# A change to a kernel

A Trainium2 kernel in raw Bass. Each change is traced through the code before it is run; then its result is given, and at the end why.

## The inputs

From the reference program:

~~~python
kernel_name = 'mk_vit_tower_postln_d1_tok_img768_r4_c78f6d'
~~~

The reference program's inputs, by name, type and shape:

~~~text
x: float32 [64, 3, 112, 112]
L0_tok_w0: float32 [12, 3, 3, 3]
L0_tok_s0: float32 [12]
L0_tok_b0: float32 [12]
L0_tok_wdw: float32 [588, 1, 3, 3]
L0_tok_sdw: float32 [588]
L0_tok_bdw: float32 [588]
L0_tok_wpw: float32 [588, 12, 1, 1]
L0_tok_spw: float32 [588]
L0_tok_bpw: float32 [588]
L0_tok_w1: float32 [48, 12, 4, 4]
L0_tok_s1: float32 [48]
L0_tok_b1: float32 [48]
L0_tok_w2: float32 [48, 48, 2, 2]
L0_tok_s2: float32 [48]
L0_tok_b2: float32 [48]
L0_tok_w3: float32 [192, 48, 2, 2]
L0_tok_s3: float32 [192]
L0_tok_b3: float32 [192]
L0_attn_W_qkv: float32 [192, 576]
L0_attn_b_qkv: float32 [576]
L0_attn_W_proj: float32 [192, 192]
L0_attn_b_proj: float32 [192]
L0_attn_W_gp: float32 [192, 49]
L0_attn_alpha: float32 []
L0_ffn_phi: float32 [4, 256, 192]
L0_ffn_w1: float32 [4, 192, 768]
L0_ffn_b1: float32 [4, 768]
L0_ffn_w2: float32 [4, 768, 192]
L0_ffn_b2: float32 [4, 192]
~~~

## The kernel

This version passes the check below. Parts that the changes do not touch are left out, as marked.

~~~python
from contextlib import ExitStack
import numpy as np
import concourse.bass as bass
from concourse import mybir
F32 = mybir.dt.float32
F32R = mybir.dt.float32r
ALU = mybir.AluOpType
ACT = mybir.ActivationFunctionType
AX_X = mybir.AxisListType.X
P = 128
IMAGES, CIN, SIDE = 64, 3, 112
GRID = 7
RS = SIDE // GRID
CH = 12
CB = P // RS
CR = CH - CB
REGIONS = GRID * GRID
HALF = IMAGES // 2
E = 192
EH = E // 2
C2 = 48
TOKENS = GRID * GRID
HALO = RS + 2
KX = CIN * HALO
KLO = 64
KS = KLO + KX
XW = SIDE + 2
GW = RS + 2
LAST_STEP = REGIONS + 2
NREG = HALF * RS
Q = RS // 4
SLOT = 64
TW = 441 + REGIONS + 588 + REGIONS
NP = GRID * CH * GRID
GROUPS = ((0, 4), (4, 7))
def strided_at(step):
    found = [(gy, 0) for gy in range(GRID) if step == GRID * gy + 7]
    return found + [(gy, 1) for gy in range(GRID) if step == min(GRID * gy + 10, LAST_STEP)]
# ... lines 39 to 49 left out
O_DW, O_BDW, O_PW, O_BPW = 0, 441, 490, 1078
TURN = (0, 1, 2)
def conv_phase(nc, a, XT, Y1, ident):
    x = a["x"]
    with ExitStack() as ctx:
        def sb(name, shape, dt=F32):
            return ctx.enter_context(nc.sbuf_tensor(name, shape, dt))
        def sem(name):
            return ctx.enter_context(nc.semaphore(name))
        space = Y1[:, :, :].rearrange("p j d -> p (j d)")
        X = sb("X", [KS, 2, HALF, XW])
        XS = sb("XS", [KS, 2, 2, HALF, HALO], F32R)
        XR = (slice(0, KX), slice(KLO, KS))
        G = sb("G", [P, 2, HALF, 3, RS])
        GQ = sb("GQ", [P, GRID + 1, 3 * NREG])
        DQ = sb("DQ", [P, 2, 3 * NREG])
        D0 = sb("D0", [P, 3, NREG])
        D = (D0, space[:, 4480:6016].rearrange("p (t n) -> p t n", t=3))
        H1 = space[:, 0:3584].rearrange("p (q b x) -> p q b x", q=4, b=HALF)
        H2 = space[:, 3584:4480].rearrange("p (h b x) -> p h b x", h=2, b=HALF)
        WD = sb("WD", [P, 2, 3, 3, 32])
        MD = sb("MD", [P, 3, 3, 3, RS])
        W0 = sb("W0", [KS, 2, 3, P], F32R)
        W0B = sb("W0B", [KS, 2, 3, P], F32R)
        WP = sb("WP", [P, 2, 7, 32])
# ... lines 75 to 77 left out
        TAB = sb("TAB", [P, 3, O_BDW])
        TBD = sb("TBD", [P, 3, REGIONS])
        TQ = sb("TQ", [P, 3, NP])
        TQB = sb("TQB", [P, 2, REGIONS])
# ... lines 82 to 89 left out
        SEL = space[0:C2, 4480:5632].rearrange("p (s n) -> p s n", n=P)
# ... lines 91 to 108 left out
        ps = ctx.enter_context(nc.psum_tensor("ps", [P, 8, 512], F32))
# ... lines 110 to 114 left out
        CST_MASKS, CST_DONE = 21, 27
        SCALED = 46
        COPIED = SCALED + 1 + 15 + 2 + 2 + 4 + 7
        TRANSPOSED = COPIED + 6
        PREP_DONE = TRANSPOSED + 3
        HALVES = ((0, NP // 2), (NP // 2, NP))
        BANKS = bank_sets()
# ... lines 122 to 150 left out
        NPAR = 24
        def wait(eng, s, n):
            if n > 0:
                eng.wait_ge(s, n)
        def strided_banks(gy, k):
            base = BANKS["c1", (gy, k)]
            return (base, base + 1, base + 2, 6 if base else 7)
        def residual(g, t):
            return GQ[:, g + 1, :].rearrange("p (b t x) -> p t b x", t=3, x=RS)[:, t]
# ... lines 160 to 179 left out
            def move_residual(r):
                gy, g = r // GRID, r % GRID
                sp.wait_ge(c0_act, 3 * (r + 1))
                if gy and g < GRID - 1:
                    sp.wait_ge(c1_mm, 2 * (gy - 1) + (1 if g + 1 < GROUPS[0][1] else 2))
                for q in range(4):
                    sp.dma_start(GQ[32 * q:32 * q + 32, g + 1, :],
                                 G[q:P:4, r % 2, :, :, :].rearrange("p b t x -> p (b t x)")).then_inc(gx[r % 2], 16)
            def move_depthwise(r):
                sp.wait_ge(dw_act, 3 * (r + 1))
                wait(sp, pw_mm, 3 * (r - 1))
                for q in range(4):
                    sp.dma_start(DQ[32 * q:32 * q + 32, r % 2, :],
                                 D[r % 2][q:P:4, :, :].rearrange("p t n -> p (t n)")).then_inc(dq[r % 2], 16)
# ... lines 194 to 211 left out
        def _(act):
            def param(dst, src):
                act.dma_start(dst, src, allow_slow_non_contiguous=True).then_inc(par, 16)
# ... lines 215 to 223 left out
            param(w1s[:, :], a["w1"].rearrange("o c a b -> o (c a b)"))
            param(w2s[:, :], a["w2"].rearrange("o c a b -> o (c a b)"))
            param(w3s[:, :, :], a["w3"].rearrange("(h o) c a b -> o h (c a b)", h=2))
            param(s123[0:C2, 0:1], a["s1"].rearrange("(c u) -> c u", u=1))
# ... lines 228 to 235 left out
            def first_gelu(r):
                act.wait_ge(c0_mm, r + 1)
                wait(act, dw_mm, r - 1)
                wait(act, gx[r % 2], 64 * (r // 2))
                for t in range(3):
                    act.activation(G[:, r % 2, :, t, :], ps[:, BANKS["c0", r] + t, :].rearrange("p (b x) -> p b x", x=RS),
                                   ACT.Gelu, bias=b0v[:, t // 2:t // 2 + 1]).then_inc(c0_act, 1)
            def depthwise_gelu(r):
                act.wait_ge(dw_mm, r + 1)
                wait(act, dq[r % 2], 64 * (r // 2))
                for t in range(3):
                    act.activation(D[r % 2][:, t, :], ps[:, BANKS["dw", r] + t, :], ACT.Gelu,
                                   bias=TBD[:, t, r:r + 1]).then_inc(dw_act, 1)
            def last_gelu(r):
                g = r % GRID
                for t in range(3):
                    act.wait_ge(pw_add, 3 * r + t + 1)
                    if g:
                        act.wait_ge(g3, 3 * r)
                    src = residual(g, t).rearrange("p b (x k) -> p k b x", k=4)
                    dst = GQ[:, g, NREG * t:NREG * t + NREG].rearrange("p (k b x) -> p k b x", k=4, b=HALF)
                    act.activation(dst, src, ACT.Gelu).then_inc(g3, 1)
            def strided_gelu(gy, k):
                lo, hi = GROUPS[k]
                act.wait_ge(c1_mm, 2 * gy + k + 1)
                for q in range(4):
                    src = ps[:, strided_banks(gy, k)[q], 0:P * (hi - lo)].rearrange("p (g b x) -> p g b x", g=hi - lo, b=HALF)
                    dst = H1[:, q, :, 4 * lo:4 * hi].rearrange("p b (g x) -> p g b x", g=hi - lo)
                    act.activation(dst, src, ACT.Gelu, bias=b1v[:, 0:1]).then_inc(c1_act, 1)
            def second_gelu(gy):
                for h in range(2):
                    act.wait_ge(c2_mm, gy + 1)
                    act.activation(H2[:, h, :, :], ps[:, 6 + h, 0:448].rearrange("p (b x) -> p b x", b=HALF),
                                   ACT.Gelu, bias=b2v[:, 0:1]).then_inc(c2_act, 1)
# ... lines 270 to 284 left out
            def step(ins):
                n[0] += 1
                ins.then_inc(cst, 1)
                pool.wait_ge(cst, n[0])
            def mark(v, pattern, base, slope):
                step(pool.affine_select(out=v, in_=v, compare_op=ALU.not_equal, fill=1.0, base=base,
                                        pattern=pattern, channel_multiplier=slope))
# ... lines 292 to 330 left out
            def step(ins, wait=True):
                n[0] += 1
                ins.then_inc(prep, 1)
                if wait:
                    dve.wait_ge(prep, n[0])
# ... lines 336 to 425 left out
            def split(r):
                gy, g = r // GRID, r % GRID
                if g == 0:
                    dve.wait_ge(x_loaded, 16 * (18 * gy + 12))
                wait(dve, c0_mm, r - 1)
                v = X[:, gy % 2, :, RS * g:RS * g + HALO]
                dve.tensor_copy(XS[:, r % 2, 0], v).then_inc(x_hi, 1)
                dve.wait_ge(x_hi, r + 1)
                dve.tensor_tensor(XS[:, r % 2, 1], v, XS[:, r % 2, 0].bitcast(F32), ALU.subtract).then_inc(x_split, 1)
            def tokens(gy):
                for o in range(2):
                    dve.wait_ge(c3_mm, 2 * gy + o + 1)
                    for h in range(2):
                        dve.tensor_scalar(XT[0:96, o, :, SLOT * h + GRID * gy:SLOT * h + GRID * gy + GRID],
                                          ps[0:96, 6 + o, 224 * h:224 * h + 224].rearrange("p (b x) -> p b x", b=HALF),
                                          b3v[:, o:o + 1], None, ALU.add).then_inc(c3_dve, 1)
# ... lines 442 to 462 left out
                def block(i, rows_, lo, n_):
                    w = WP[:, s, i, :].rearrange("p (c y) -> p c y", y=4)[:, lo:lo + n_]
                    return dve.tensor_tensor(w, rows_.unsqueeze(2).broadcast_to([P, n_, 4]),
                                             mL[:, :].unsqueeze(1).broadcast_to([P, n_, 4]), ALU.mult)
# ... lines 467 to 476 left out
            def add(r):
                dve.wait_ge(gx[r % 2], 64 * (r // 2 + 1))
                for t in range(3):
                    dve.wait_ge(pw_mm, 3 * r + t + 1)
                    v = residual(r % GRID, t)
                    dve.scalar_tensor_tensor(out=v, in0=ps[:, BANKS["pw", r] + t, :].rearrange("p (b x) -> p b x", x=RS),
                                             scalar=TQB[:, t // 2, r:r + 1], in1=v, op0=ALU.add, op1=ALU.add).then_inc(pw_add, 1)
# ... lines 484 to 577 left out
                def blocks(src, to, w, start, stop):
                    for q in range(4):
                        m, of = slice(32 * q, 32 * q + 32), 32 * ((q + to) % 4)
                        ins = mm(ps[of:of + 32, base + to, :], WP[m, r % 2, w, :], DQ[m, r % 2, NREG * src:NREG * src + NREG],
                                 start=start, stop=stop)
                    return ins
# ... lines 584 to 595 left out
                def part(kx, rest, start, stop):
                    for q in range(4):
                        for h in range(2):
                            m = 32 * ((q + (2 if rest else h)) % 4)
                            at = NREG * (2 if rest else h) + P * kx
                            w = W1[m:m + 32, 1 + h if rest else 0, kx, :]
                            ins = mm(ps[64 * h:64 * h + 64, strided_banks(gy, k)[q], 0:P * (hi - lo)], w, GQ[m:m + 32, lo:hi, at:at + P],
                                     start=start, stop=stop)
                    return ins
# ... lines 605 to 611 left out
            def second_conv(gy):
                pe.wait_ge(c1_act, 8 * (gy + 1))
                for y in range(2):
                    for kx in range(2):
                        for t in range(2):
                            for h in range(2):
                                rows = slice(64 * h, 64 * h + 64)
                                ins = mm(ps[64 * t:64 * t + 64, 6 + h, 0:448], W2[rows, y, kx, :], H1[rows, 2 * t + y, :, kx:28:2],
                                         start=(y + kx == 0), stop=(y + kx == 2))
                ins.then_inc(c2_mm, 1)
            def third_conv(gy):
                pe.wait_ge(c2_act, 2 * (gy + 1))
                for o in range(2):
                    for h in range(2):
                        for kx in range(2):
                            ins = mm(ps[0:96, 6 + o, 224 * h:224 * h + 224], W3[:, kx, o, :], H2[:, h, :, kx:14:2],
                                     start=(kx == 0), stop=(kx == 1))
                    ins.then_inc(c3_mm, 1)
# ... lines 630 to 644 left out
def attention_weights(Y1):
    space = Y1[:, :, :].rearrange("p j d -> p (j d)")
    lo = HALF * E - 6 * E - 2 * TOKENS - 2 * E
    WQ = space[0:EH + 1, lo:lo + 6 * E].rearrange("p (h n) -> p h n", h=2)
    WGP = space[0:EH, lo + 6 * E:lo + 6 * E + 2 * TOKENS].rearrange("p (h n) -> p h n", h=2)
    WPJ = space[0:EH, lo + 6 * E + 2 * TOKENS:HALF * E].rearrange("p (h n) -> p h n", h=2)
    return WQ, WGP, WPJ
def load_attention_weights(dma, a, Y1, done):
    WQ, WGP, WPJ = attention_weights(Y1)
    dma(WQ[0:EH, :, :], a["wqkv"].rearrange("(h k) n -> k h n", h=2)).then_inc(done, 16)
    dma(WQ[EH:EH + 1, 1, :], a["bqkv"].rearrange("(u n) -> u n", u=1)).then_inc(done, 16)
    dma(WGP[:, :, :], a["wgp"].rearrange("(h k) n -> k h n", h=2)).then_inc(done, 16)
    dma(WPJ[:, :, :], a["wproj"].rearrange("(h k) n -> k h n", h=2)).then_inc(done, 16)
EXPERTS, HID = 4, 768
SLOTS = 256
NS = EXPERTS * SLOTS
SCH = NS // P
LOW, HIGH = slice(0, SLOT), slice(SLOT, P)
KE = EH + 1
class FeedForwardWeights:
    def __init__(self, nc, ctx):
        def sb(name, shape, dt=F32):
            return ctx.enter_context(nc.sbuf_tensor(name, shape, dt, side="right"))
        def sem(name):
            return ctx.enter_context(nc.semaphore(name))
# ... lines 670 to 691 left out
    def columns(self, e):
        return slice(HID * e, HID * e + HID)
def attention_phase(nc, a, XT, Y1, ident, fw):
    PAIRS = HALF
    GP = 4
    STEPS = PAIRS // GP
    KG = 49
    EA = EH + 1
    RW = KG + E
    HK = ((slice(0, EH), 0), (slice(0, EA), 1))
    IMG = (slice(0, SLOT), slice(SLOT, P))
    with ExitStack() as ctx:
        def sb(name, shape, dt=F32):
            return ctx.enter_context(nc.sbuf_tensor(name, shape, dt))
        def sem(name):
            return ctx.enter_context(nc.semaphore(name))
        WQ, WGP, WPJ = attention_weights(Y1)
        WQT = sb("WQT", [EH, 3, 2, E + 1])
        GM = sb("GM", [EA, 2, E + 1])
        WR = sb("WR", [EA, 2, RW])
        RI = sb("RI", [EA, E])
        UT = sb("UT", [EA, 2, GP, P])
        VP = sb("VP", [P, 3, GP, E])
        GA = sb("GA", [P, GP, KG])
        SS = sb("SS", [P, GP, KG])
        SC = sb("SC", [P, GP, KG])
        BG = sb("BG", [P, GP, SLOT])
        GT = sb("GT", [SLOT, GP, P])
        BD = sb("BD", [P, GP, P])
        BT = sb("BT", [P, GP, P])
# ... lines 722 to 728 left out
        ps = ctx.enter_context(nc.psum_tensor("psa", [P, 8, 512], F32))
        UB, RB, SB_, GB, TB, WB, OB = 0, 2, 4, 5, 6, 7, 6
# ... lines 731 to 766 left out
        BY_DVE = 2
        def wait(eng, s, n):
            if n > 0:
                eng.wait_ge(s, n)
        def group(g):
            return slice(GP * g, GP * g + GP)
        def normalized(eng, j):
            return eng.tensor_scalar(Y1[:, j, :], Y1[:, j, :], mv[:, j, 0:1], mv[:, j, 1:2], ALU.subtract, ALU.mult)
# ... lines 775 to 838 left out
            def queries(g):
                pe.wait_ge(gm_cp, 2)
                wait(pe, u_cp, g)
                for o, n in ((0, EH), (1, EA)):
                    for rows, h in HK:
                        ins = mm(ps[0:n, UB + o, :], GM[rows, h, EH * o:EH * o + n], XT[rows, h, group(g), :], start=(h == 0), stop=(h == 1))
                ins.then_inc(u_mm, 1)
            def gates_turned(g):
                pe.wait_ge(soft1, g + 1)
                wait(pe, y_cp, g - 1)
                for k in range(GP):
                    ins = nc.tensor.transpose(ps[0:SLOT, TB, P * k:P * k + P], BG[:, k, :], ident[:, :])
                ins.then_inc(gt_mm, 1)
            def weights_turned(g):
                pe.wait_ge(soft2, g + 1)
                wait(pe, y_cp, g)
                for k in range(GP):
                    ins = nc.tensor.transpose(ps[:, WB, P * k:P * k + P], BD[:, k, :], ident[:, :])
                ins.then_inc(bt_mm, 1)
            def gates_and_values(g):
                pe.wait_ge(wr_cp, 2)
                wait(pe, vp_cp, g)
                for k in range(GP):
                    lo = RW * (k % 2)
                    for rows, h in HK:
                        ins = mm(ps[:, RB + k // 2, lo:lo + RW], XT[rows, h, GP * g + k, :], WR[rows, h, :], start=(h == 0), stop=(h == 1))
                ins.then_inc(r_mm, 1)
            def gate_products(g):
                pe.wait_ge(gt_cp, g + 1)
                wait(pe, soft2, g)
                for k in range(GP):
                    for i in range(2):
                        ins = mm(ps[IMG[i], GB, KG * k:KG * k + KG], GT[:, k, IMG[i]], GT[:, k, SLOT * i:SLOT * i + KG], start=True, stop=True)
                ins.then_inc(gg_mm, 1)
# ... lines 873 to 885 left out
            def scores(g):
                pe.wait_ge(u_cp, g + 1)
                wait(pe, ss_cp, g)
                for k in range(GP):
                    for i in range(2):
                        for rows, h in HK:
                            ins = mm(ps[IMG[i], SB_, KG * k:KG * k + KG], UT[rows, h, k, IMG[i]],
                                     XT[rows, h, GP * g + k, SLOT * i:SLOT * i + KG], start=(h == 0), stop=(h == 1))
                ins.then_inc(s_mm, 1)
            def phi_turned():
                pe.wait_ge(fw.phi_in, 16 * 3)
                pe.wait_ge(u_cp, STEPS)
                pe.wait_ge(vp_cp, STEPS)
                for k in range(2):
                    for c in range(SCH):
                        ins = nc.tensor.transpose(ps[:, 2 * k + c // 4, P * (c % 4):P * (c % 4) + P], fw.PH[:, c, P * k:P * k + P], ident[:, :])
                ins.then_inc(fw.phi_mm, 1)
# ... lines 903 to 930 left out
            def queries_out(g):
                act.wait_ge(u_mm, g + 1)
                wait(act, s_mm, g)
                act.activation(UT[0:EH, 0, :, :], ps[0:EH, UB, :].rearrange("p (k n) -> p k n", k=GP), ACT.Copy)
                act.activation(UT[:, 1, :, :], ps[0:EA, UB + 1, :].rearrange("p (k n) -> p k n", k=GP), ACT.Copy).then_inc(u_cp, 1)
            def gate_gelu(g):
                act.wait_ge(r_mm, g + 1)
                wait(act, soft1, g)
                v = ps[:, RB:RB + 2, 0:2 * RW].rearrange("p b (k n) -> p b k n", k=2)[:, :, :, 0:KG]
                act.activation(GA[:, :, :].rearrange("p (b k) n -> p b k n", b=2), v, ACT.Gelu).then_inc(glu, 1)
            def values_out(g):
                wait(act, o_mm, g - 2)
                v = ps[:, RB:RB + 2, 0:2 * RW].rearrange("p b (k n) -> p b k n", k=2)[:, :, :, KG:RW]
                act.activation(VP[:, g % 3, :, :].rearrange("p (b k) n -> p b k n", b=2), v, ACT.Copy).then_inc(vp_cp, 1)
            def weights_exp(g):
                act.wait_ge(sub2, g + 1)
                act.activation(SC[:, :, :], SC[:, :, :], ACT.Exp).then_inc(exp2, 1)
            def gates_exp(g):
                act.wait_ge(sub1, g + 1)
                act.activation(GA[:, :, :], GA[:, :, :], ACT.Exp).then_inc(exp1, 1)
            def scores_out(g):
                act.wait_ge(s_mm, g + 1)
                wait(act, prod, g)
                act.activation(SS[:, :, :], ps[:, SB_, 0:GP * KG].rearrange("p (k n) -> p k n", k=GP), ACT.Copy).then_inc(ss_cp, 1)
            def outputs_out(g):
                act.wait_ge(o_mm, g + 1)
                act.activation(Y1[:, group(g), :].rearrange("p (b k) d -> p b k d", b=2),
                               ps[:, OB:OB + 2, 0:2 * E].rearrange("p b (k d) -> p b k d", k=2), ACT.Copy).then_inc(y_cp, 1)
            def upper_rounded(experts):
                act.wait_ge(fw.upper_in, 16 * EXPERTS)
                for e in experts:
                    act.activation(fw.W1[:, 0, fw.columns(e)], fw.RAW[:, e, :], ACT.Copy).then_inc(fw.upper_hi, 1)
            def lower_rounded(experts):
                act.wait_ge(fw.lower_in, 32 * EXPERTS)
                for e in experts:
                    act.activation(fw.W1[:, 2, fw.columns(e)], fw.RAW[:, e, :], ACT.Copy)
                    act.activation(fw.W1[LOW, 3, fw.columns(e)], fw.RAW[LOW, e, :], ACT.Copy).then_inc(fw.lower_hi, 1)
            def bias_rounded(half):
                act.wait_ge(fw.bias_in, 16 * 2)
                n = slice(2 * HID * half, 2 * HID * half + 2 * HID)
                act.activation(fw.W1[SLOT:KE, 3, n], fw.FB[SLOT:KE, n], ACT.Copy).then_inc(fw.bias_hi, 1)
            def phi_rounded():
                act.wait_ge(fw.phi_mm, 1)
                for k, rows, at in ((0, P, 0), (2, P, 2), (3, SLOT, 2)):
                    ins = act.activation(fw.PT[0:rows, k, :].rearrange("p (c n) -> p c n", c=2), ps[0:rows, at:at + 2, :], ACT.Copy)
                ins.then_inc(fw.phi_hi, 1)
            for s in range(STEPS + 2):
                if s < STEPS:
                    queries_out(s)
                    gate_gelu(s)
                if 1 <= s <= STEPS:
                    weights_exp(s - 1)
                if s < STEPS:
                    gates_exp(s)
                    values_out(s)
                if s >= 2:
                    outputs_out(s - 2)
                if s < STEPS:
                    scores_out(s)
                if s in (1, 2):
                    upper_rounded((2 * s - 2, 2 * s - 1))
                if s in (3, 6):
                    bias_rounded(s // 3 - 1)
                if s in (4, 5):
                    lower_rounded((2 * s - 8, 2 * s - 7))
                if s == STEPS:
                    phi_rounded()
        @block.vector
        def _(dve):
            n = [0]
            def step(ins):
                n[0] += 1
                ins.then_inc(link, 1)
                dve.wait_ge(link, n[0])
            def wide(v):
                return v.unsqueeze(2).broadcast_to([P, GP, KG])
            for w, at in ((0, 1), (2, 3)):
                dve.wait_ge(tr, at)
                for o in range(2):
                    dve.tensor_copy(WQT[:, w, o, :], ps[0:EH, 2 * w + o, 0:E + 1]).then_inc(wq_cp, 1)
            dve.wait_ge(zero, 1)
            dve.tensor_copy(RI[0:EH, EH:E], ident[0:EH, 0:EH])
            dve.wait_ge(wr_mm, 1)
            for i, rows in enumerate((EH, EA)):
                dve.tensor_copy(WR[0:rows, i, :], ps[0:rows, 4 + i, 0:RW]).then_inc(wr_cp, 1)
            def gates_turned_out(g):
                dve.wait_ge(gt_mm, g + 1)
                wait(dve, gg_mm, g)
                dve.tensor_copy(GT[:, :, :], ps[0:SLOT, TB, :].rearrange("p (k n) -> p k n", k=GP)).then_inc(gt_cp, 1)
            def weights_turned_out(g):
                dve.wait_ge(bt_mm, g + 1)
                wait(dve, o_mm, g)
                dve.tensor_copy(BT[:, :, :], ps[:, WB, :].rearrange("p (k n) -> p k n", k=GP)).then_inc(bt_cp, 1)
            def products(g):
                return ps[:, GB, 0:GP * KG].rearrange("p (k n) -> p k n", k=GP)
            def weights_lowered(g):
                dve.wait_ge(gg_mm, g + 1)
                dve.wait_ge(ss_cp, g + 1)
                wait(dve, soft2, g)
                dve.tensor_tensor(SC[:, :, :], SS[:, :, :], products(g), ALU.mult).then_inc(prod, 1)
                dve.wait_ge(prod, g + 1)
                step(dve.tensor_reduce(red[:, 0], SC[:, :, :], AX_X, ALU.max))
                dve.tensor_tensor(SC[:, :, :], SC[:, :, :], wide(red[:, 0]), ALU.subtract).then_inc(sub2, 1)
            def gates_lowered(g):
                dve.wait_ge(glu, g + 1)
                step(dve.tensor_reduce(red[:, 1], GA[:, :, :], AX_X, ALU.max))
                dve.tensor_tensor(GA[:, :, :], GA[:, :, :], wide(red[:, 1]), ALU.subtract).then_inc(sub1, 1)
            def weights_mixed(g):
                dve.wait_ge(exp2, g + 1)
                if g == 0:
                    dve.wait_ge(sig, 2)
                step(dve.tensor_reduce(red[:, 2], SC[:, :, :], AX_X, ALU.add))
                step(dve.reciprocal(red[:, 2], red[:, 2]))
                step(dve.tensor_scalar(red[:, 2], red[:, 2], al[:, 2:3], None, ALU.mult))
                step(dve.tensor_tensor(SC[:, :, :], SC[:, :, :], wide(red[:, 2]), ALU.mult))
                wait(dve, bt_mm, g)
                for i, rows in enumerate(IMG):
                    ins = dve.scalar_tensor_tensor(out=BD[rows, :, SLOT * i:SLOT * i + KG], in0=products(g)[rows], scalar=al[rows, 1:2],
                                                   in1=SC[rows, :, :], op0=ALU.mult, op1=ALU.add)
                ins.then_inc(soft2, 1)
            def gates_scaled(g):
                dve.wait_ge(exp1, g + 1)
                step(dve.tensor_reduce(red[:, 3], GA[:, :, :], AX_X, ALU.add))
                step(dve.reciprocal(red[:, 3], red[:, 3]))
                wait(dve, gt_mm, g)
                dve.tensor_tensor(BG[:, :, 0:KG], GA[:, :, :], wide(red[:, 3]), ALU.mult).then_inc(soft1, 1)
            def statistics(g):
                dve.wait_ge(y_cp, g + 1)
                for k in range(GP):
                    ins = dve.bn_stats(st[:, k, :], Y1[:, GP * g + k, :])
                step(ins)
                dve.memset(scratch[:, :], 0.0)
                for k in range(GP):
                    ins = dve.bn_aggr(mv[:, GP * g + k, :], st[:, k, :])
                ins.then_inc(stat, 1)
                dve.wait_ge(stat, g + 1)
            def upper_rest(experts):
                for e in experts:
                    dve.wait_ge(fw.upper_hi, e + 1)
                    n = fw.columns(e)
                    dve.tensor_tensor(fw.W1[:, 1, n], fw.RAW[:, e, :], fw.W1[:, 0, n].bitcast(F32), ALU.subtract).then_inc(fw.upper_lo, 1)
            def lower_rest(experts):
                for e in experts:
                    dve.wait_ge(fw.lower_hi, e + 1)
                    n = fw.columns(e)
                    dve.tensor_tensor(fw.W1[HIGH, 2, n], fw.RAW[HIGH, e, :], fw.W1[HIGH, 2, n].bitcast(F32), ALU.subtract).then_inc(fw.lower_lo, 1)
            def bias_rest(half):
                dve.wait_ge(fw.bias_hi, half + 1)
                n = slice(2 * HID * half, 2 * HID * half + 2 * HID)
                dve.tensor_tensor(fw.W1[EH:KE, 3, n], fw.FB[EH:KE, n], fw.W1[EH:KE, 3, n].bitcast(F32), ALU.subtract).then_inc(fw.bias_lo, 1)
            def phi_rest():
                dve.tensor_copy(fw.PT[HIGH, 3, :], nil[HIGH, 0:1].broadcast_to([SLOT, NS])).then_inc(fw.phi_lo, 1)
                dve.wait_ge(fw.phi_hi, 1)
                for c in range(2):
                    n = slice(512 * c, 512 * c + 512)
                    dve.tensor_tensor(fw.PT[:, 1, n], ps[:, c, :], fw.PT[:, 0, n].bitcast(F32), ALU.subtract)
                    ins = dve.tensor_tensor(fw.PT[HIGH, 2, n], ps[HIGH, 2 + c, :], fw.PT[HIGH, 2, n].bitcast(F32), ALU.subtract)
                ins.then_inc(fw.phi_lo, 1)
            for s in range(STEPS + 2):
                if 1 <= s <= STEPS:
                    gates_turned_out(s - 1)
                if s >= 2:
                    weights_turned_out(s - 2)
                if 1 <= s <= STEPS:
                    weights_lowered(s - 1)
                if s < STEPS:
                    gates_lowered(s)
                if 1 <= s <= STEPS:
                    weights_mixed(s - 1)
                if s < STEPS:
                    gates_scaled(s)
                if 2 <= s < STEPS:
                    statistics(s - 2)
                if s in (2, 3):
                    upper_rest((2 * s - 4, 2 * s - 3))
                if s in (4, 7):
                    bias_rest(s // 3 - 1)
                if s in (5, 6):
                    lower_rest((2 * s - 10, 2 * s - 9))
            statistics(STEPS - 2)
            phi_rest()
            statistics(STEPS - 1)
            dve.wait_ge(rstd, 2 * STEPS)
            for k in range(BY_DVE):
                ins = normalized(dve, PAIRS - GP + k)
            step(ins)
HH = HID // 2
STAGES = 2 * EXPERTS
ROTATING = 2
JOBS = ("y", "l", "t", "w", "cd", "zt")
IN_TURN = ("l", "t", "w", "cd", "zt")
def pair_items():
    items = [(item, at - STAGES) for item, at in (
        (("y", 0), 0.5), (("y", 1), 1.5), (("l", 0), 2.5), (("l", 1), 3.5),
        (("t", 0), 3.55), (("t", 1), 4.65), (("expt",), 5.25), (("expc",), 5.26), (("dt",), 6.15))]
    for s in range(STAGES):
        items += [(("h", s), s), (("z", s), s + 1.1), (("ze", s), s + 1.1), (("w", s), s - 1.8),
                  (("w2", s), s + 2.3), (("zt", s), s + 1.4)]
    items += [(("cd", e), 2 * e - (1.4 if e else 0.85)) for e in range(EXPERTS)]
    return items + [(("sum", 0), 6.97), (("sum", 1), 7.97), (("sum", 2), STAGES + 0.95),
                    (("out",), STAGES + 1.97), (("norm",), STAGES + 2.97)]
ORDER = ("h", "z", "ze", "w", "w2", "out", "zt", "y", "l", "cd", "t", "expt", "expc", "dt", "sum", "norm")
def ffn_stage(pairs):
    found = []
    for r in pairs:
        for item, at in pair_items():
            t = round(at + STAGES * r, 3)
            if 0 <= t < STAGES:
                found.append((t, ORDER.index(item[0]), item, r))
    return [(r, item) for _, _, item, r in sorted(found)]
def jobs_of(pairs):
    jobs = [x for x in ffn_stage(pairs) if x[1][0] in JOBS]
    return {x: n for n, x in enumerate(jobs)}
JOBS_BEFORE_0 = len(jobs_of((1,)))
JOBS_BEFORE_1 = JOBS_BEFORE_0 + len(jobs_of((0, 1)))
STAGE_JOBS = len(jobs_of((-1, 0, 1)))
def turns_of(pairs):
    return [x for x in jobs_of(pairs) if x[1][0] in IN_TURN]
TURNS_BEFORE_0 = len(turns_of((1,)))
TURNS_BEFORE_1 = TURNS_BEFORE_0 + len(turns_of((0, 1)))
assert len(turns_of((-1, 0, 1))) % ROTATING == 0
class Stage:
    def __init__(self, j, parity, pairs):
        self.j, self.parity = j, parity
        self.pairs, self.events, self.jobs = pairs, ffn_stage(pairs), jobs_of(pairs)
        self.fixed = isinstance(j, int) and j < 1
        self.before = jobs_of(((1,) if j == 0 else ()) if self.fixed else (-1, 0, 1))
        if self.fixed:
            self.first = JOBS_BEFORE_0 if j == 0 else 0
            self.turn = TURNS_BEFORE_0 if j == 0 else 0
        else:
            last = pairs == (-1,)
            self.first = JOBS_BEFORE_1 - (JOBS_BEFORE_0 if last else 0)
            self.turn = TURNS_BEFORE_1 - (TURNS_BEFORE_0 if last else 0)
    def times(self, r, per, more):
        if isinstance(self.j, int):
            v = (self.j + r) * per + more
            return v if v > 0 else None
        assert (1 + r) * per + more > 0
        return self.j * per + (r * per + more)
    def job(self, n):
        if self.fixed:
            return self.first + n if self.first + n > 0 else None
        return self.times(-1, STAGE_JOBS, self.first + n)
    def bank(self, r, ev):
        return (self.turn + turns_of(self.pairs).index((r, ev))) % ROTATING
    def free(self, r, ev):
        turns = turns_of(self.pairs)
        n = turns.index((r, ev))
        if n >= ROTATING:
            return self.job(self.jobs[turns[n - ROTATING]] + 1)
        before = list(self.before)
        if not before:
            return None
        earlier = [i for i, x in enumerate(before) if x[1][0] in IN_TURN][n - ROTATING]
        return self.job(earlier + 1 - len(before))
    def ready(self, r, *items):
        done = [self.jobs[r, i] + 1 for i in items if (r, i) in self.jobs]
        done += [self.before[r + 1, i] + 1 - len(self.before) for i in items
                 if (r, i) not in self.jobs and (r + 1, i) in self.before]
        return self.job(max(done)) if done else None
def ffn_phase(nc, Y1, ident, out, fw):
    PAIRS = HALF
    KT = TOKENS
    PT, W1, W2, B2 = fw.PT, fw.W1, fw.W2, fw.B2
    TERMS = ((P, 0, 0), (P, 0, 1), (P, 1, 0), (P, 2, 2), (KE, 3, 3))
    IMG = (slice(0, SLOT), slice(SLOT, P))
    with ExitStack() as ctx:
        def sb(name, shape, dt=F32):
            return ctx.enter_context(nc.sbuf_tensor(name, shape, dt))
        def sem(name):
            return ctx.enter_context(nc.semaphore(name))
        YP = sb("YP", [P, 2, 2 * P])
        YT = sb("YT", [P, 2, 4, P], F32R)
        LS = sb("LS", [P, NS])
        C = sb("C", [P, 2, NS])
        CS = sb("CS", [P, 2, EXPERTS])
        LT = sb("LT", [P, SCH, 2, KT])
        DT = sb("DT", [P, SCH, 2, SLOT])
        CT = sb("CT", [P, 2, 2, P])
        D = sb("FD", [P, 2, 2, SLOTS], F32R)
        R = sb("R", [P, 2, 2, HID], F32R)
        HF = sb("HF", [P, 4, 2, HH])
        ZS = sb("ZS", [P, 2, HH])
        ZT = sb("ZT", [P, 2, 3, P])
        ones = sb("ones", [P, 2])
        mx = sb("mx", [P, 2])
        mt = sb("mt", [P, 2 * SCH])
        mi = sb("mi", [P, 2 * SCH])
        ss = sb("ss", [P, 2])
        acc = sb("acc", [P, E])
        o = sb("fo", [P, 2, E])
        st = sb("fst", [P, 6])
        scratch = sb("fscratch", [P, 1])
        mv = sb("fmv", [P, 2])
        eps = sb("feps", [P, 2])
        ps = ctx.enter_context(nc.psum_tensor("psf", [P, 8, 512], F32))
        HB, ZB, OB, MB = 0, 4, 5, 6
        def bank(g, r, ev):
            return ps[:, MB + g.bank(r, ev), :] if ev[0] in IN_TURN else ps[:, ZB, HH:512]
        prep = sem("f_prep")
        zero = sem("f_zero")
        yp = sem("f_yp")
        m_mm = sem("f_m_mm")
        w_hi = sem("f_w_hi")
        d_hi = sem("f_d_hi")
        m_cp = sem("f_m_cp")
        negmax = sem("f_negmax")
        c_ex = sem("f_c_ex")
        lt_sub = sem("f_lt_sub")
        lt_ex = sem("f_lt_ex")
        dt_ok = sem("f_dt_ok")
        h_mm = sem("f_h_mm")
        h_act = sem("f_h_act")
        z_mm = sem("f_z_mm")
        z_cp = sem("f_z_cp")
        y_hi = sem("f_y_hi")
        w_mm = sem("f_w_mm")
        link = sem("f_link")
        olink = sem("f_olink")
        var = sem("f_var")
        rstd = sem("f_rstd")
        o_ok = sem("f_o_ok")
        o_st = sem("f_o_st")
        stored = sem("f_stored")
        block = ctx.enter_context(nc.Block())
        LINKS, OLINKS, O_READ, CS_READ = 5, 10, 8, 7
        PREPARED = 6
        def stages(eng, body):
            body(Stage(-1, 1, (1,)))
            body(Stage(0, 0, (0, 1)))
            with eng.Fori(0, PAIRS // 2 - 1) as i:
                for s in range(2):
                    body(Stage(i * 2 + (1 + s), (1 + s) % 2, (-1, 0, 1)))
            body(Stage(PAIRS - 1, 1, (-1, 0)))
            body(Stage(PAIRS, 0, (-1,)))
        def wait(eng, s, value):
            if value is not None:
                eng.wait_ge(s, value)
        @block.sync
        def _(sp):
            sp.nop().then_inc(stored, 1)
            with sp.Fori(0, PAIRS // 2) as i:
                for s in range(2):
                    sp.wait_ge(o_ok, i * 2 + (s + 1))
                    for h in range(2):
                        sp.dma_start(out[bass.ds(i * 2 + (s + HALF * h), 1), :, :].rearrange("b n d -> (b n) d"),
                                     o[SLOT * h:SLOT * h + KT, s, :]).then_inc(o_st, 16)
                    sp.wait_ge(o_st, i * 64 + (32 * s + 32))
                    sp.nop().then_inc(stored, 1)
            sp.wait_ge(o_st, 32 * PAIRS)
        @block.gpsimd
        def _(pool):
            pool.memset(ones[:, 0:1], 1.0)
            pool.memset(ones[:, 1:2], 0.0)
            pool.memset(eps[:, 0:1], 1e-5)
            pool.memset(eps[:, 1:2], -0.5).then_inc(zero, 1)
            pool.memset(DT[:, :, :, KT:SLOT], 0.0).then_inc(zero, 1)
            pool.wait_ge(zero, 2)
            def body(g):
                for r, ev in g.events:
                    if ev == ("y", 0):
                        wait(pool, m_cp, g.job(0))
                        s = (g.parity + r) % 2
                        src = Y1[:, bass.ds(g.j + r, 1), :] if not isinstance(g.j, int) else Y1[:, g.j + r:g.j + r + 1, :]
                        pool.tensor_copy(YP[:, s, 0:E].unsqueeze(1), src)
                        pool.tensor_copy(YP[:, s, E:2 * P].unsqueeze(1), src[:, :, P:E]).then_inc(yp, 1)
                    if ev[0] == "dt":
                        wait(pool, link, g.times(r, LINKS, 5))
                        wait(pool, m_cp, g.ready(r - 1, ("cd", EXPERTS - 1)))
                        for half in range(2):
                            cs = slice(SCH // 2 * half, SCH // 2 * half + SCH // 2)
                            pool.tensor_tensor(DT[:, cs, :, 0:KT], LT[:, cs, :, :],
                                               mi[:, :].rearrange("p (c i) -> p c i", i=2)[:, cs].unsqueeze(3).broadcast_to([P, SCH // 2, 2, KT]),
                                               ALU.mult).then_inc(dt_ok, 1)
                            wait(pool, dt_ok, g.times(r, 2, half + 1))
                    if ev[0] == "out":
                        wait(pool, var, g.times(r, 1, 1))
                        pool.tensor_tensor(mv[:, 1:2], mv[:, 1:2], eps[:, 0:1], ALU.add).then_inc(rstd, 1)
                        wait(pool, rstd, g.times(r, 2, 1))
                        pool.tensor_tensor(mv[:, 1:2], mv[:, 1:2], eps[:, 1:2], ALU.pow).then_inc(rstd, 1)
            stages(pool, body)
        @block.tensor
        def _(pe):
            mm = nc.tensor.matmul
            pe.wait_ge(prep, PREPARED)
            pe.wait_ge(zero, 2)
            def body(g):
                for r, ev in g.events:
                    kind, i = ev[0], ev[1] if len(ev) > 1 else None
                    s = (g.parity + r) % 2
                    if kind in JOBS:
                        b = bank(g, r, ev)
                        if kind in IN_TURN:
                            wait(pe, m_cp, g.free(r, ev))
                    if kind == "h":
                        e, cols = i // 2, slice(HH * (i % 2), HH * (i % 2) + HH)
                        wait(pe, m_cp, g.ready(r, ("w", i), ("cd", e)))
                        wait(pe, h_act, g.times(r, 2 * STAGES, 2 * i))
                        for c in range(2):
                            for n, (pd, pr) in enumerate(((0, 0), (0, 1), (1, 0))):
                                for img in range(2):
                                    ins = mm(ps[:, HB + 2 * c + img, 0:HH], D[IMG[img], e % 2, pd, P * c:P * c + P],
                                             R[IMG[img], e % 2, pr, cols], start=(n == 0), stop=(n == 2))
                            ins.then_inc(h_mm, 1)
                    if kind == "z":
                        wait(pe, h_act, g.times(r, 2 * STAGES, 2 * i + 2))
                        wait(pe, z_cp, g.times(r, STAGES, i))
                        if i < 2:
                            wait(pe, m_cp, g.ready(r + 1, ("y", i)))
                        for c in range(2):
                            for img in range(2):
                                ins = mm(ps[IMG[img], ZB, 0:HH], CT[:, i // 2 % 2, c, IMG[img]], HF[:, 2 * (i % 2) + c, img, :],
                                         start=(c == 0), stop=(c == 1))
                        ins.then_inc(z_mm, 1)
                    if kind == "zt":
                        wait(pe, z_cp, g.times(r, STAGES, i + 1))
                        for x in range(3):
                            ins = nc.tensor.transpose(b[:, P * x:P * x + P], ZS[:, i % 2, P * x:P * x + P], ident[:, :])
                    if kind == "w2":
                        wait(pe, m_cp, g.ready(r, ("zt", i)))
                        if i == 0:
                            if g.fixed:
                                pe.wait_ge(fw.last_in, 16 * 2)
                            wait(pe, olink, g.times(r - 1, OLINKS, O_READ))
                        for x in range(3):
                            ins = mm(ps[:, OB, 0:E], ZT[:, i % 2, x, :], W2[:, 3 * i + x, :],
                                     start=(i + x == 0), stop=(i == STAGES - 1 and x == 2))
                        ins.then_inc(w_mm, 1)
                    if kind == "y":
                        wait(pe, yp, g.times(r, 1, 1))
                        if i:
                            wait(pe, m_cp, g.ready(r, ("y", 0)))
                        ins = nc.tensor.transpose(b[:, 0:P], YP[:, s, P * i:P * i + P], ident[:, :])
                    if kind == "l":
                        wait(pe, m_cp, g.ready(r, ("y", 0), ("y", 1)))
                        for n, (rows, py, pw) in enumerate(TERMS):
                            ins = mm(b[:, :], YT[0:rows, s, py, :], PT[0:rows, pw, 512 * i:512 * i + 512], start=(n == 0), stop=(n == 4))
                    if kind == "t":
                        wait(pe, m_cp, g.ready(r, ("l", i)))
                        for c in range(4):
                            lo = P * (4 * i + c)
                            ins = nc.tensor.transpose(b[:, P * c:P * c + P], LS[:, lo:lo + P], ident[:, :])
                    if kind == "w":
                        for n, (rows, py, pw) in enumerate(TERMS):
                            ins = mm(b[:, 0:HH], YT[0:rows, s, py, :], W1[0:rows, pw, HH * i:HH * i + HH], start=(n == 0), stop=(n == 4))
                    if kind == "cd":
                        wait(pe, c_ex, g.times(r, 1, 1))
                        wait(pe, dt_ok, g.times(r, 2, 2))
                        for c in range(2):
                            v = DT[:, 2 * i + c, :, :].rearrange("p i n -> p (i n)")
                            nc.tensor.transpose(b[:, P * c:P * c + P], v, ident[:, :])
                        for c in range(2):
                            lo = SLOTS * i + P * c
                            ins = nc.tensor.transpose(b[:, SLOTS + P * c:SLOTS + P * c + P], C[:, s, lo:lo + P], ident[:, :])
                    if kind in JOBS:
                        ins.then_inc(m_mm, 1)
            stages(pe, body)
        @block.scalar
        def _(act):
            def body(g):
                for r, ev in g.events:
                    kind, i = ev[0], ev[1] if len(ev) > 1 else None
                    s = (g.parity + r) % 2
                    if kind in JOBS:
                        n = g.jobs[r, ev]
                        b = bank(g, r, ev)
                    if kind in ("y", "w", "cd"):
                        wait(act, m_mm, g.job(n + 1))
                    if kind == "y":
                        act.activation(YT[:, s, 2 * i, :], b[:, 0:P], ACT.Copy).then_inc(y_hi, 1)
                    if kind == "w":
                        act.activation(R[:, i // 2 % 2, 0, HH * (i % 2):HH * (i % 2) + HH], b[:, 0:HH], ACT.Copy).then_inc(w_hi, 1)
                    if kind == "cd":
                        act.activation(D[:, i % 2, 0, :], b[:, 0:SLOTS], ACT.Copy).then_inc(d_hi, 1)
                    if kind == "expc":
                        wait(act, negmax, g.times(r, 1, 1))
                        wait(act, olink, g.times(r - 2, OLINKS, CS_READ))
                        act.activation(C[:, s, :], LS[:, :], ACT.Exp, bias=mx[:, 1:2]).then_inc(c_ex, 1)
                    if kind == "expt":
                        wait(act, lt_sub, g.times(r, 2, 2))
                        act.activation(LT[:, :, :, :], LT[:, :, :, :], ACT.Exp).then_inc(lt_ex, 1)
                    if kind == "h":
                        for c in range(2):
                            wait(act, h_mm, g.times(r, 2 * STAGES, 2 * i + c + 1))
                            wait(act, z_mm, g.times(r, STAGES, i - 1))
                            act.activation(HF[:, 2 * (i % 2) + c, :, :], ps[:, HB + 2 * c:HB + 2 * c + 2, 0:HH],
                                           ACT.Gelu_apprx_tanh).then_inc(h_act, 1)
            stages(act, body)
        @block.vector
        def _(dve):
            dve.wait_ge(zero, 1)
            for slot in range(2):
                dve.tensor_copy(YT[HIGH, slot, 3, :], ones[HIGH, 1:2].broadcast_to([SLOT, P])).then_inc(prep, 1)
            dve.wait_ge(prep, 2)
            for slot in range(2):
                for row in (SLOT, EH):
                    dve.tensor_copy(YT[row:row + 1, slot, 3, :], ones[row:row + 1, 0:1].broadcast_to([1, P])).then_inc(prep, 1)
            assert PREPARED == 6
            def body(g):
                for r, ev in g.events:
                    kind, i = ev[0], ev[1] if len(ev) > 1 else None
                    s = (g.parity + r) % 2
                    def step(n, ins):
                        ins.then_inc(link, 1)
                        wait(dve, link, g.times(r, LINKS, n))
                    def ostep(n, ins):
                        ins.then_inc(olink, 1)
                        wait(dve, olink, g.times(r, OLINKS, n))
                    if kind in JOBS:
                        n = g.jobs[r, ev]
                        b = bank(g, r, ev)
                        wait(dve, m_mm, g.job(n + 1))
                    if kind == "w":
                        e, cols = i // 2, slice(HH * (i % 2), HH * (i % 2) + HH)
                        wait(dve, w_hi, g.times(r, STAGES, i + 1))
                        dve.tensor_tensor(R[:, e % 2, 1, cols], b[:, 0:HH], R[:, e % 2, 0, cols].bitcast(F32),
                                          ALU.subtract).then_inc(m_cp, 1)
                    if kind == "cd":
                        wait(dve, d_hi, g.times(r, EXPERTS, i + 1))
                        dve.tensor_tensor(D[:, i % 2, 1, :], b[:, 0:SLOTS], D[:, i % 2, 0, :].bitcast(F32), ALU.subtract)
                        dve.tensor_copy(CT[:, i % 2, :, :], b[:, SLOTS:].rearrange("p (c n) -> p c n", c=2)).then_inc(m_cp, 1)
                    if kind == "y":
                        wait(dve, y_hi, g.times(r, 2, i + 1))
                        rows = LOW if i else slice(0, P)
                        dve.tensor_tensor(YT[rows, s, 2 * i + 1, :], b[rows, 0:P], YT[rows, s, 2 * i, :].bitcast(F32),
                                          ALU.subtract).then_inc(m_cp, 1)
                    if kind == "l":
                        wait(dve, c_ex, g.times(r - 1, 1, 1))
                        dve.tensor_copy(LS[:, 512 * i:512 * i + 512], b[:, :]).then_inc(m_cp, 1)
                        if i == 1:
                            wait(dve, m_cp, g.job(n + 1))
                            step(1, dve.tensor_reduce(mx[:, 0:1], LS[:, :], AX_X, ALU.max))
                            dve.tensor_scalar(mx[:, 1:2], mx[:, 0:1], -1.0, None, ALU.mult).then_inc(negmax, 1)
                    if kind == "t":
                        v = b[:, :].rearrange("p (c i n) -> p c i n", c=4, n=SLOT)[:, :, :, 0:KT]
                        m = mt[:, 8 * i:8 * i + 8]
                        step(2 + i, dve.tensor_reduce(m.rearrange("p (c i) -> p c i", i=2), v, AX_X, ALU.max))
                        wide = m.rearrange("p (c i) -> p c i", i=2).unsqueeze(3).broadcast_to([P, 4, 2, KT])
                        if i == 0:
                            wait(dve, dt_ok, g.times(r - 1, 2, 2))
                        dve.tensor_tensor(LT[:, 4 * i:4 * i + 4, :, :], v, wide, ALU.subtract).then_inc(m_cp, 1)
                        wait(dve, m_cp, g.job(n + 1))
                        dve.memset(scratch[:, :], 0.0).then_inc(lt_sub, 1)
                    if kind == "dt":
                        wait(dve, lt_ex, g.times(r, 1, 1))
                        step(4, dve.tensor_reduce(mt[:, :].rearrange("p (c i) -> p c i", i=2), LT[:, :, :, :], AX_X, ALU.add))
                        step(5, dve.reciprocal(mi[:, :], mt[:, :]))
                    if g.fixed and ev == ("ze", EXPERTS):
                        dve.wait_ge(fw.last_in, 16 * 2)
                    if kind == "ze":
                        wait(dve, z_mm, g.times(r, STAGES, i + 1))
                        dve.tensor_copy(ZS[:, i % 2, :], ps[:, ZB, 0:HH]).then_inc(z_cp, 1)
                    if kind == "zt":
                        wait(dve, w_mm, g.times(r, STAGES, i - 1))
                        dve.tensor_copy(ZT[:, i % 2, :, :], b[:, 0:3 * P].rearrange("p (x n) -> p x n", n=P)).then_inc(m_cp, 1)
                    if kind == "sum" and i == 0:
                        wait(dve, c_ex, g.times(r, 1, 1))
                        ostep(1, dve.tensor_reduce(CS[:, s, :], C[:, s, :].rearrange("p (e n) -> p e n", e=EXPERTS), AX_X, ALU.add))
                    if kind == "sum" and i == 1:
                        ostep(2, dve.tensor_reduce(ss[:, 0:1], CS[:, s, :], AX_X, ALU.add))
                        ostep(3, dve.reciprocal(ss[:, 1:2], ss[:, 0:1]))
                        ostep(4, dve.tensor_scalar(acc[:, :], B2[:, 0, :], CS[:, s, 0:1], None, ALU.mult))
                    if kind == "sum" and i:
                        for e in ((1,), (2, 3))[i - 1]:
                            ostep(4 + e, dve.scalar_tensor_tensor(out=acc[:, :], in0=B2[:, e, :], scalar=CS[:, s, e:e + 1],
                                                                  in1=acc[:, :], op0=ALU.mult, op1=ALU.add))
                    if kind == "out":
                        wait(dve, w_mm, g.times(r, STAGES, STAGES))
                        ostep(O_READ, dve.tensor_tensor(acc[:, :], acc[:, :], ps[:, OB, 0:E], ALU.add))
                        y = Y1[:, bass.ds(g.j + r, 1), :] if not isinstance(g.j, int) else Y1[:, g.j + r:g.j + r + 1, :]
                        ostep(9, dve.scalar_tensor_tensor(out=acc[:, :].unsqueeze(1), in0=acc[:, :].unsqueeze(1), scalar=ss[:, 1:2],
                                                          in1=y, op0=ALU.mult, op1=ALU.add))
                        ostep(10, dve.bn_stats(st[:, :], acc[:, :]))
                        dve.memset(scratch[:, :], 0.0)
                        dve.bn_aggr(mv[:, :], st[:, :]).then_inc(var, 1)
                    if kind == "norm":
                        wait(dve, rstd, g.times(r, 2, 2))
                        wait(dve, stored, g.times(r, 1, 1))
                        dve.tensor_scalar(o[:, s, :], acc[:, :], mv[:, 0:1], mv[:, 1:2], ALU.subtract, ALU.mult).then_inc(o_ok, 1)
                        wait(dve, o_ok, g.times(r, 1, 1))
            stages(dve, body)
def tower(nc, a, out):
    with ExitStack() as ctx:
        ident = ctx.enter_context(nc.sbuf_tensor("ident", [P, P], F32))
        Y1 = ctx.enter_context(nc.sbuf_tensor("Y1", [P, HALF, E], F32))
        with ExitStack() as tokens:
            XT = tokens.enter_context(nc.sbuf_tensor("XT", [EH + 1, 2, HALF, P], F32))
            conv_phase(nc, a, XT, Y1, ident)
            fw = FeedForwardWeights(nc, ctx)
            attention_phase(nc, a, XT, Y1, ident, fw)
        ffn_phase(nc, Y1, ident, out, fw)
_NAMES = {"x": "x", "wqkv": "L0_attn_W_qkv", "bqkv": "L0_attn_b_qkv", "wproj": "L0_attn_W_proj",
          "bproj": "L0_attn_b_proj", "wgp": "L0_attn_W_gp", "alpha": "L0_attn_alpha", "phi": "L0_ffn_phi",
          "fw1": "L0_ffn_w1", "fb1": "L0_ffn_b1", "fw2": "L0_ffn_w2", "fb2": "L0_ffn_b2",
          **{n: "L0_tok_" + n for n in ("w0", "s0", "b0", "wdw", "sdw", "bdw", "wpw", "spw", "bpw",
                                        "w1", "s1", "b1", "w2", "s2", "b2", "w3", "s3", "b3")}}
def kernel(**inputs):
    import concourse.bacc as bacc
    from concourse.bass_utils import run_bass_kernel_spmd
    nc = bacc.Bacc("TRN2", target_bir_lowering=False, num_devices=1)
    arrays, a = {}, {}
    for short, name in _NAMES.items():
        v = np.ascontiguousarray(inputs[name])
        if v.ndim == 0:
            v = v.reshape(1)
        arrays[f"in_{short}"] = v
        a[short] = nc.dram_tensor(f"in_{short}", v.shape, mybir.dt.from_np(v.dtype), kind="ExternalInput").ap()
    out = nc.dram_tensor("out_tokens", (IMAGES, TOKENS, E), F32, kind="ExternalOutput").ap()
    tower(nc, a, out)
    r = run_bass_kernel_spmd(nc, [arrays], core_ids=[0])
    return r.results[0]["out_tokens"]
~~~

## The check

Each version is built for the chip and then run in the instruction-level simulator with its race detector on. The run must end, and the outputs must be finite and agree with the reference within bounds. A version can fail by a data race, a semaphore race, a deadlock, NaN or inf, wrong values, a read of memory that it has not written, or a refusal by the build. The simulator fills memory that was never written with NaN and refuses most reads of bytes that still belong to an earlier tile.

## Change 1, to the kernel above

~~~diff
--- before.py
+++ after.py
@@ -1125,7 +1125,7 @@
         (("t", 0), 3.55), (("t", 1), 4.65), (("expt",), 5.25), (("expc",), 5.26), (("dt",), 6.15))]
     for s in range(STAGES):
         items += [(("h", s), s), (("z", s), s + 1.1), (("ze", s), s + 1.1), (("w", s), s - 1.8),
-                  (("w2", s), s + 2.3), (("zt", s), s + 1.4)]
+                  (("w2", s), s + 2.3), (("zt", s), s + 2.15)]
     items += [(("cd", e), 2 * e - (1.4 if e else 0.85)) for e in range(EXPERTS)]
     return items + [(("sum", 0), 6.97), (("sum", 1), 7.97), (("sum", 2), STAGES + 0.95),
                     (("out",), STAGES + 1.97), (("norm",), STAGES + 2.97)]
@@ -1358,6 +1358,7 @@
                                      start=(i + x == 0), stop=(i == STAGES - 1 and x == 2))
                         ins.then_inc(w_mm, 1)
                     if kind == "y":
+                        wait(pe, z_cp, g.times(r - 1, STAGES, i))
                         wait(pe, yp, g.times(r, 1, 1))
                         if i:
                             wait(pe, m_cp, g.ready(r, ("y", 0)))
~~~

### Trace

1. The diff, hunk by hunk.
 - Hunk 1: `("zt", s)` moves from `s + 1.4` to `s + 2.15`. This touches event order on every engine, `m_mm`/`m_cp` job numbers, banks 6 and 7, `ZS`, `ZT` and the stage in which zt(6) runs.
 - Hunk 2: PE waits on `z_cp` before each `y` transpose into bank 4.

2. Static counts. A full stage still has l 2, t 2, w 8, cd 4 and zt 8, so 24 turns, and with two y it has 26 jobs. The evenness assert holds. Stage -1, pairs (1,), has l0, l1, t0, t1, w0, cd0, w1 = 7 turns and 9 jobs. Stage 0 now has zt0..zt5, w2..w7, cd1..cd3 plus those 7 = 22 turns and 24 jobs. JOBS_BEFORE_1 = 33 and TURNS_BEFORE_1 = 29.

3. Final stage (-1,). It now holds zt6 at 0.15 and zt7 at 1.15. Jobs really before it are 33 + 30*26 + (26-9) = 830; `first` gives 31*26 + 33 - 9 = 830. Turns are 29 + 720 + 17 = 766, even, and 29 - 7 = 22 is even too. Numbering agrees.

4. Does `free` go wrong there, since `before` is a full list while stage 31 lacks r=1? The full list ends in zt5 (7.15), cd0 (7.15), w1 (7.2), so offsets are -1 and 0. The real stage ends in zt4 (6.15), zt5 (7.15). Offset -1 demands zt4 copied and offset 0 demands zt5 copied, which are the bank's previous users. It closes by those counts. At stage 0, `before` ends in cd0, w1, which are the true last turns.

5. Rotation in a middle stage: zt6 0.15, w2 0.2, cd1 0.6, zt7 1.15, w3 1.2, zt0 2.15, w4 2.2, l0 2.5, cd2 2.6. Each takes the bank of two turns earlier, after `wait(pe, m_cp, g.free(r, ev))`. DVE's m_cp for w and cd follows `w_hi`/`d_hi`, so ACT's read is covered as well.

6. `ZS`, two slots. ze(i) writes slot i%2 at i+1.1, ze(i+1) writes the other at i+2.1, zt(i) reads at i+2.15, and ze(i+2) rewrites at i+3.1. Can that last write overtake the transpose? DVE's own zt(i), earlier in its order, passes `wait(dve, m_mm, g.job(n + 1))`. No overtaking. PE's read is behind `z_cp` at i+1.

7. `ZT` and w2. w2(i) at i+2.3 waits `g.ready(r, ("zt", i))`. For i=6, t=0.3 and zt6 at 0.15 lie in one stage, so `self.jobs` holds it; i=7 is 1.3 against 1.15. i=5 is 7.3 against 7.15, same stage. DVE's zt(i) waits `w_mm` for w2(i-2), which PE issued at i+0.3. `out` at 1.97 comes after w2(7) at 1.3, and w2(0) at 2.3 waits olink for that `out`. Bank 5 stays ordered.

8. Bank 4 carries z in columns 0:384 and y in 384:512. Formerly zt(0) at 1.4 made PE wait for ze(0) before y(1) at 1.5, and zt(7) at 0.4 did so for y(0) at 0.5. Both are gone. Would y now write the bank while DVE reads it? The Trainium skill's PSUM page counts a same-bank, same-quadrant overlap as a collision even at disjoint columns. The new wait has value 8*(j+r-1)+i. At r=1, y(0) needs 8j, meaning ze(7) of pair j-1, whose event is at 0.1; y(1) needs 8j+1, meaning ze(0) at 1.1. These are exactly the preceding readers. ACT's y read then cannot meet DVE's ze read either. In the other direction, z(0) and z(1) wait for `("y", i)`'s m_cp.

9. Edges of the new wait. Stage -1: -8 and -7, so None, and no z exists. Stage 0: y(0) None, y(1) 1. Loop stages: `assert (1 + r) * per + more > 0` gets r=0, so 8 or 9. Stages 31 and 32 have no y. `z_cp` is incremented by DVE's ze alone, so the wait has one source.

10. Deadlock? PE, ACT, DVE and Pool walk one list. y(1) waits for ze(0), whose inputs are z(0) at 1.1 and y(0)'s copy at 0.5, both earlier. zt waits for older copies; w2 waits for the zt just before it. Ties: zt4 and dt at 6.15, zt5 and cd0 at 7.15; ORDER puts zt first on every engine. zt4 needs neither. No wait points forward.

11. Other uses of the lost early zt: `CT` is rewritten by cd(e) at 2e-1.4 after DVE's ze(2e-3) at 2e-1.9 waited `z_mm`; `HF` is guarded by `z_mm` directly. For cd0 at 7.15 the reader is z(5) at 6.1, with ze(5) likewise before it. Neither depended on zt.

12. Weighing: job numbers, bank turns and two-slot lifetimes all follow the later zt, and no shape or allocation changes. The riskiest access is the y transpose into bank 4 beside DVE's ze read; `wait(pe, z_cp, g.times(r - 1, STAGES, i))` closes it. The forecast is a pass.

Verdict before the run: it passes the check (chance of passing: 95 in 100).

### Result

The version passed the check. It also gave the right result on a Trainium2 chip.

## Why change 1 passed

A near version failed with a data race:

~~~text
PsumBankConflict: PSUM bank conflict (core 0): DVE READ(psf) and the earlier PE WRITE(psf) both use PSUM bank 4, partitions 0-31, and nothing orders them: the earlier instruction is PE instruction #6121 and engine DVE is only synchronized with PE instructions through #6115.
Prior Instruction I-11334 :  PE Matmult wait:S[f_m_cp]>=11 out=[dt.float32@psf_set+2432:[[4096, 128], [1, 128]]] in=[dt.float32@ident_set:[[128, 128], [1, 128]], dt.float32@YP_set+384:[[512, 128], [1, 128]]] start_tensor_calc=True stop_tensor_calc=True is_transpose=True tile_size=(128, 128) tile_position=(0, 0)  update:S[f_m_mm]++1
[cut]
~~~

From that version to this one:

~~~diff
--- before.py
+++ after.py
@@ -1359,4 +1359,5 @@
                         ins.then_inc(w_mm, 1)
                     if kind == "y":
+                        wait(pe, z_cp, g.times(r - 1, STAGES, i))
                         wait(pe, yp, g.times(r, 1, 1))
                         if i:
~~~

Moving zt(i) to i+2.15 strips PE of a wait it had borrowed. In the starting kernel zt(0) at 1.4 took `wait(pe, z_cp, g.times(r, STAGES, i + 1))` before y(1) at 1.5, and zt(7) at 0.4 did so before y(0) at 0.5. Both z and y use bank 4: columns 0:384 and 384:512.

The near run shows the loss. Offset 2432 is 4*512+384 and `YP_set+384` is slot 1, second half, so the PE instruction is y(1). Its wait, `f_m_cp>=11`, is 9+1+1, which places it in stage 0. The DVE read is likely ze(0)'s `tensor_copy` from `ps[:, ZB, 0:HH]`.

The added `wait(pe, z_cp, g.times(r - 1, STAGES, i))` gives 1 there and 8j+i in later stages: the copies of ze(7) and ze(0). The opposite direction is held by z(0) and z(1) waiting on `g.ready(r + 1, ("y", i))`.

The deciding rule, from the Trainium skill's PSUM page and the message, is that two engines may not overlap in one bank and quadrant, even at disjoint columns.

The trace in hindsight. The forecast was right. Step 8 decided it: it named the two lost waits, the shared bank and the values 8j and 8j+1, and the near run shows the hazard it described for y(1). No message shows the y(0) case against ze(7). The recounts agree: 22 turns and 24 jobs in stage 0, 33 and 29 before the loop, 830 jobs and 766 turns before the last stage, and offsets -1 and 0 meaning zt4 and zt5. None rested on left-out lines. The pass supports the absence of a deadlock argued in step 10, and the chip run gave the right result as well.

To carry over. When a software-pipelined event is moved later, list the waits its engine executed at the old place and check which later accesses relied on them, including accesses to other columns of the same PSUM bank.
